# A change to a kernel

A Trainium2 kernel in Tile for eight cores. Each change is traced through the code before it is run; then its result is given, and at the end why.

## The inputs

From the reference program:

~~~python
kernel_name = 'mk_xattn_seq_d1_seqx_r2_51e4e8'
~~~

The reference program's inputs, by name, type and shape, before any split over the cores:

~~~text
x: bfloat16 [4, 2048, 640]
ctx_768: bfloat16 [4, 154, 384]
L0_xattn_Wq: bfloat16 [640, 640]
L0_xattn_Wk: bfloat16 [384, 640]
L0_xattn_Wv: bfloat16 [384, 640]
L0_xattn_Wq_ca: bfloat16 [4, 640]
L0_xattn_Wk_ca: bfloat16 [384, 640]
L0_xattn_Wv_ca: bfloat16 [384, 640]
L0_xattn_Wout: bfloat16 [640, 640]
L0_xattn_b_out: bfloat16 [640]
~~~

## The kernel

This version passes the check below.

~~~python
import ml_dtypes
import numpy as np
from concourse import mybir, bass
from concourse.libnrt import PhysicalAddress, get_dma_mask_from_physical, logical_to_physical_core_id
BATCH = ("core_a", "core_b")
F32 = mybir.dt.float32
BF = mybir.dt.bfloat16
ALU = mybir.AluOpType
AX = mybir.AxisListType
ACTF = mybir.ActivationFunctionType
H, NH, D, SK, CAD, S = 640, 8, 80, 150, 384, 2048
SC = float(1.0 / np.sqrt(80.0))
CQ = 193
PAIRS = [(j, h) for j in range(5) for h in range(NH) if max(128 * j, D * h) < min(128 * j + 128, D * h + D)]
JH = [[h for (jj, h) in PAIRS if jj == j] for j in range(5)]
JOFF = [PAIRS.index((j, JH[j][0])) for j in range(5)]
def input_shard_spec():
    return {"x": (BATCH, None, None), "ctx_768": (BATCH, None, None)}
def _consts():
    p = np.arange(128)
    m = np.zeros((128, 5, 8), np.float32)
    for j in range(5):
        for h in range(8):
            v = 128 * j + p - D * h
            m[:, j, h] = (v >= 0) & (v < D)
    mask2 = np.stack([((p // 4) % 8) == h for h in range(8)], 1).astype(np.float32)
    sel = np.zeros((128, 128), np.float32)
    for t in range(4):
        sel[t] = (p % 4) == t
    cb = np.concatenate([np.eye(128, dtype=np.float32), sel, m.reshape(128, 40), mask2], 1).astype(ml_dtypes.bfloat16)
    idx = np.linspace(0, CAD - 1, S).astype(np.int64)
    e = np.zeros((2, 98, 1024), np.float32)
    for half in range(2):
        for t in range(1024):
            w = t // 512
            c = idx[1024 * half + t] - 191 * half - 95 * w
            e[half, c, t] = 1.0
    return cb, e.astype(ml_dtypes.bfloat16)
def kernel(tc, ins, outs):
    nc = tc.nc
    out = outs[0]
    x, ctx = ins["x"], ins["ctx_768"]
    W = {k: ins["L0_xattn_" + k][:] if k == "b_out" else ins["L0_xattn_" + k][:, :] for k in ("Wq", "Wk", "Wv", "Wq_ca", "Wk_ca", "Wv_ca", "Wout", "b_out")}
    cb, e = _consts()
    id_d = nc.inline_tensor(np.eye(128, dtype=np.float32), name="const_i")
    cb_d = nc.inline_tensor(cb, name="const_b")
    e_d = nc.inline_tensor(e, name="const_e")
    pid = nc.sync.partition_id()
    half = nc.sync.snap(pid % 2)
    big = tc.sbuf_pool(name="big", bufs=1)
    work = tc.sbuf_pool(name="work", bufs=2)
    psA = tc.psum_pool(name="psA", bufs=2)
    psB = tc.psum_pool(name="psB", bufs=3)
    psU = tc.psum_pool(name="psU", bufs=1)
    with big as bp, work as wp, psA as pa, psB as pb, psU as pu:
        T = lambda shape, dt, name: bp.tile(shape, dt, name=name)
        NT = 8
        y = [T([128, H], BF, f"y{i}") for i in range(NT)]
        EN = mybir.EngineType
        early = tc.sbuf_pool(name="early", bufs=1)
        ep = early.__enter__()
        T2 = lambda shape, dt, name: ep.tile(shape, dt, name=name)
        ctx1 = T2([128, CAD], BF, "ctx1")
        ctx2 = T2([26, CAD], BF, "ctx2")
        can = T2([4, CAD], BF, "can")
        wqca = T2([4, H], BF, "wqca")
        cbt = T([128, cb.shape[1]], BF, "cbt")
        et = T([98, 1024], BF, "et")
        xT = T2([128, 5, S], BF, "xT")
        wq = T2([128, 5, H], BF, "wq")
        wqT = T2([128, 5, H], BF, "wqT")
        wk = T2([128, 3, H], BF, "wk")
        wv = T2([128, 3, H], BF, "wv")
        wkca = T2([128, 3, H], BF, "wkca")
        wvca = T2([128, 3, H], BF, "wvca")
        wo = T([128, 5, H], BF, "wo")
        xb = T([128, NT, H], BF, "xb")
        bb = T([128, H], BF, "bb")
        wz = T2([128, 512], BF, "wz")
        def wload(eng, t, w):
            eng.dma_start(out=t[:], in_=w.rearrange("(k p) f -> p k f", p=128))
        tok0 = [half * 1024, half * 1024 + 512, 1024 - half * 1024, 1536 - half * 1024]
        def xtload(g):
            nc.sync.dma_start_transpose(out=xT[:, :, 512 * g:512 * g + 512], in_=x[0, bass.ds(tok0[g], 512), :])
        manual = tc.manual_schedule(engines={EN.PE, EN.Activation, EN.DVE, EN.Pool, EN.SP})
        manual.__enter__()
        idf_t = T([128, 128], F32, "idf")
        idf = idf_t[:]
        nc.scalar.dma_start(out=cbt[:], in_=cb_d[:, :])
        nc.scalar.dma_start(out=wqca[:], in_=W["Wq_ca"])
        nc.scalar.dma_start(out=can[:], in_=ctx[0, 150:154, :])
        xtload(0)
        nc.scalar.dma_start(out=ctx1[:], in_=ctx[0, 0:128, :])
        nc.scalar.dma_start(out=ctx2[:], in_=ctx[0, 128:154, :])
        wload(nc.scalar, wq, W["Wq"])
        halfv = nc.vector.snap(nc.vector.partition_id() % 2)
        xtload(1)
        nc.sync.dma_start_transpose(out=wqT[:], in_=W["Wq"])
        xtload(2)
        xtload(3)
        nc.sync.dma_start(out=et[:], in_=e_d[bass.ds(half, 1), :, :].squeeze(0))
        nc.sync.dma_start(out=xb[:], in_=x[0, bass.ds(half * 1024, 1024), :].rearrange("(t p) f -> p t f", p=128))
        nc.sync.dma_start(out=idf, in_=id_d[:, :])
        nc.sync.dma_start(out=bb[:], in_=W["b_out"].partition_broadcast(128))
        wload(nc.sync, wo, W["Wout"])
        mask1 = cbt[:, 256:296].rearrange("p (j h) -> p j h", h=8)
        mask2 = cbt[:, 296:304]
        idb = cbt[:, 0:128]
        sel = cbt[0:4, 128:256]
        bank = lambda dt=F32, nm="pb": pb.tile([128, 512 if dt == F32 else 1024], dt, name="pb")
        nc.vector.memset(wz[:], 0.0)
        dummy = wp.tile([128, 1], F32, name="dummy")
        nc.scalar.activation(dummy[:], wz[:, 0:1], ACTF.Exp)
        encT = T2([128, 3, 288], BF, "encT")
        caT = T2([128, 3, 160], BF, "caT")
        xbt = T2([128, 16, 8, 32], BF, "xbt")
        vz = T([128, 10, 160], BF, "vz")
        pp = [T([128, 8, 160], BF, f"pp{i}") for i in range(2)]
        nc.gpsimd.memset(encT[:, :, 144:160], 0.0)
        nc.gpsimd.memset(caT[:], 0.0)
        nc.gpsimd.memset(xbt[:], 0.0)
        nc.gpsimd.memset(xbt[:, :, :, 24:25], 1.0)
        nc.gpsimd.memset(vz[:], 0.0)
        for t in pp:
            nc.gpsimd.memset(t[:, :, 150:160], 0.0)
        ps = bank()
        for i in range(8):
            nc.tensor.matmul(ps[:], wz[:, 0:128], wz[:], start=True, stop=True)
        ps = bank(BF)
        for j in range(5):
            nc.tensor.transpose(ps[:, 4 * j:4 * j + 4], wqca[:, 128 * j:128 * j + 128], idb[0:4, 0:4])
        wbd = T2([128, 5, 8, 4], BF, "wbd")
        nc.vector.tensor_tensor(
            wbd[:], ps[:, 0:20].rearrange("p (j t) -> p j t", t=4).unsqueeze(2).to_broadcast([128, 5, 8, 4]),
            mask1.unsqueeze(3).to_broadcast([128, 5, 8, 4]), ALU.mult)
        ps = bank()
        nc.tensor.matmul(ps[:, 0:CAD], sel, can[:], start=True, stop=True)
        psca = ps
        cabd = T2([128, 8, CQ], BF, "cabd")
        def cabuild(h0, h1):
            nc.vector.tensor_tensor(
                cabd[:, h0:h1], psca[:, bass.ds(halfv * 191, CQ)].unsqueeze(1).to_broadcast([128, h1 - h0, CQ]),
                mask2[:, h0:h1].unsqueeze(2).to_broadcast([128, h1 - h0, CQ]), ALU.mult)
        cabd2 = cabd[:].rearrange("p h c -> p (h c)")
        mu = T([128, 1], F32, "mu")
        kp = T([128, 4, 128], BF, "kp")
        qT = T([128, 5, 1024], BF, "qT")
        pca = {}
        def enctr():
            ps = bank(BF)
            ps3 = ps[:, 0:480].rearrange("p (k c) -> p k c", c=160)
            for k in range(3):
                nc.tensor.transpose(ps3[:, k, 0:128], ctx1[:, 128 * k:128 * k + 128], idb)
                nc.tensor.transpose(ps3[:, k, 128:154], ctx2[:, 128 * k:128 * k + 128], idb[0:26, 0:26])
            nc.vector.tensor_copy(encT[:, :, 0:150], ps3[:, :, 0:150])
            nc.vector.tensor_copy(caT[:, :, 150:154], ps3[:, :, 150:154])
            nc.vector.tensor_copy(encT[:, :, 160:288], encT[:, :, 0:128])
        def kprime(g):
            ps = bank()
            for k in range(5):
                for q in range(4):
                    nc.tensor.matmul(ps[32 * q:32 * q + 32, 0:128], wbd[:, k].rearrange("p h t -> p (h t)"),
                                     xT[:, k, 512 * g + 128 * q:512 * g + 128 * q + 128],
                                     start=(k == 0), stop=(k == 4), skip_group_check=True)
            if g == 0:
                for k in range(5):
                    for q in range(4):
                        nc.tensor.matmul(ps[32 * q:32 * q + 32, 128:129], wbd[:, k].rearrange("p h t -> p (h t)"),
                                         xT[:, k, 0:1], start=False, stop=(k == 4), skip_group_check=True)
                nc.vector.tensor_scalar(kp[:, g, :], ps[:, 0:128], ps[:, 128:129], SC, op0=ALU.subtract, op1=ALU.mult)
                nc.vector.tensor_copy(mu[:], ps[:, 128:129])
                return
            nc.vector.tensor_scalar(kp[:, g, :], ps[:, 0:128], mu[:], SC, op0=ALU.subtract, op1=ALU.mult)
        def quad(g, hp):
            if hp == 0:
                pca[g] = ep.tile([128, 4, 8 * CQ], BF, name="pca", bufs=3)
            t = pca[g]
            ss = [pa.tile([128, 2, 512], F32, name="s") for _ in range(2)]
            for q in range(4):
                nc.tensor.matmul(ss[q // 2][:, q % 2, 0:2 * CQ], kp[32 * q:32 * q + 32, g, :],
                                 cabd2[32 * q:32 * q + 32, 2 * CQ * hp:2 * CQ * hp + 2 * CQ], start=True, stop=True)
            for a in range(2):
                nc.scalar.activation(t[:, 2 * a:2 * a + 2, 2 * CQ * hp:2 * CQ * hp + 2 * CQ], ss[a][:, :, 0:2 * CQ], ACTF.Exp)
        def qproj(g, m, eng=None):
            ps = bank()
            for k in range(5):
                nc.tensor.matmul(ps[:], wq[:, k, 128 * m:128 * m + 128], xT[:, k, 512 * g:512 * g + 512],
                                 start=(k == 0), stop=(k == 4))
            if eng is None:
                nc.vector.tensor_copy(qT[:, m, 512 * g:512 * g + 512], ps[:])
            else:
                nc.scalar.copy(qT[:, m, 512 * g:512 * g + 512], ps[:])
        u = pu.tile([128, 512], F32, name="u")
        def xbproj(g):
            for a in range(2):
                ps = bank()
                p4 = ps[:].rearrange("p (t h x) -> p t h x", t=2, h=8)
                for t in range(2):
                    kt = 4 * g + 2 * a + t
                    for j in range(5):
                        n = len(JH[j])
                        nc.tensor.matmul(p4[:, t, JH[j][0]:JH[j][0] + n, 0:24], xT[:, j, 128 * kt:128 * kt + 128],
                                         bbk[:, JOFF[j]:JOFF[j] + n, :],
                                         start=(t == 0 and j == 0), stop=(j == 4), skip_group_check=True)
                nc.vector.tensor_copy(xbt[:, 4 * g + 2 * a:4 * g + 2 * a + 2, :, 0:24], p4[:, :, :, 0:24])
        def capv(g):
            for q in range(4):
                kt = 4 * g + q
                for h in range(8):
                    r = 32 * (h % 4)
                    nc.tensor.matmul(u[r:r + 32, CQ * (h // 4):CQ * (h // 4) + CQ], xbt[:, kt, h, :],
                                     pca[g][:, q, CQ * h:CQ * h + CQ],
                                     start=(kt == 0 and h < 4), stop=(kt == 15), skip_group_check=True)
        kb = T([128, 12, SK], BF, "kb")
        def kproj(j0, j1):
            ps = bank()
            for j in range(j0, j1):
                for k in range(3):
                    nc.tensor.matmul(ps[:, SK * (j - j0):SK * (j - j0) + SK], wk[:, k, 128 * j:128 * j + 128], encT[:, k, 0:SK],
                                     start=(j == j0 and k == 0), stop=(k == 2), skip_group_check=True)
            for j in range(j0, j1):
                n = len(JH[j])
                nc.vector.scalar_tensor_tensor(
                    kb[:, JOFF[j]:JOFF[j] + n, :], ps[:, SK * (j - j0):SK * (j - j0) + SK].unsqueeze(1).to_broadcast([128, n, SK]), SC,
                    mask1[:, j, JH[j][0]:JH[j][0] + n].unsqueeze(2).to_broadcast([128, n, SK]), op0=ALU.mult, op1=ALU.mult)
        k2 = T([128, 5, 4], F32, "k2")
        k2d = T([128, 5, 3], F32, "k2d")
        k2b = T([128, 5, 8, 3], BF, "k2b")
        bbk = T([128, 12, 24], BF, "bbk")
        def k2proj():
            ps = bank()
            pk = ps[:, 0:20].rearrange("p (j t) -> p j t", t=4)
            for j in range(5):
                for k in range(3):
                    nc.tensor.matmul(pk[:, j, :], wkca[:, k, 128 * j:128 * j + 128], caT[:, k, 150:154],
                                     start=(j == 0 and k == 0), stop=(k == 2), skip_group_check=True)
            nc.vector.tensor_scalar_mul(k2[:], pk, SC)
            nc.vector.tensor_tensor(k2d[:], k2[:, :, 0:3], k2[:, :, 3:4].to_broadcast([128, 5, 3]), ALU.subtract)
            nc.vector.tensor_tensor(k2b[:], k2d[:].unsqueeze(2).to_broadcast([128, 5, 8, 3]),
                                    mask1.unsqueeze(3).to_broadcast([128, 5, 8, 3]), ALU.mult)
        def bproj():
            ps = bank()
            pbm = ps[:, 0:120].rearrange("p (j x) -> p j x", x=24)
            for jo in range(5):
                for j in range(5):
                    nc.tensor.matmul(pbm[:, jo, :], wqT[:, j, 128 * jo:128 * jo + 128], k2b[:, j].rearrange("p h t -> p (h t)"),
                                     start=(jo == 0 and j == 0), stop=(j == 4), skip_group_check=True)
            for j in range(5):
                n = len(JH[j])
                nc.vector.tensor_tensor(
                    bbk[:, JOFF[j]:JOFF[j] + n, :], pbm[:, j, :].unsqueeze(1).to_broadcast([128, n, 24]),
                    mask1[:, j, JH[j][0]:JH[j][0] + n].unsqueeze(2).to_broadcast([128, n, 24]), ALU.mult)
        VC = [sorted({(128 * c) // 160, (128 * c + 127) // 160}) for c in range(10)]
        def vproj(cs, eng):
            ps = bank()
            off, cps = 0, []
            for c in cs:
                n = 80 * len(VC[c])
                st = (128 * c) % 160
                h0 = VC[c][0]
                for k in range(3):
                    nc.tensor.matmul(ps[:, off:off + n], encT[:, k, st:st + 128], wv[:, k, 80 * h0:80 * h0 + n],
                                     start=(c == cs[0] and k == 0), stop=(k == 2), skip_group_check=True)
                split = 160 - st if st else 128
                for i, h in enumerate(VC[c]):
                    lo, hi = (0, min(split, 128)) if i == 0 else (split, 128)
                    r = lo
                    while r < hi:
                        step = min(hi - r, {0: 128, 32: 32, 64: 64, 96: 32}[r])
                        cps.append((r, step, c, 80 * i, off + 80 * i))
                        r += step
                off += n
            for r, step, c, o, po in cps:
                if eng == "act":
                    nc.scalar.copy(vz[r:r + step, c, o:o + 80], ps[r:r + step, po:po + 80])
                else:
                    nc.vector.tensor_copy(vz[r:r + step, c, o:o + 80], ps[r:r + step, po:po + 80])
        v2 = T([128, 2, 4, 80], BF, "v2")
        def v2proj():
            for a in range(2):
                ps = bank()
                for k in range(3):
                    nc.tensor.matmul(ps[:, 0:320], caT[:, k, 26:154], wvca[:, k, 320 * a:320 * a + 320], start=(k == 0), stop=(k == 2))
                nc.vector.tensor_copy(v2[96:128, a].rearrange("p h d -> p (h d)"), ps[96:128, 0:320])
        def v2place():
            for h in range(4):
                c, r = divmod(160 * h + 150, 128)
                nc.sync.dma_start(out=vz[r:r + 4, c::5, 0:80], in_=v2[124:128, :, h, :])
        def warm(n):
            ps = bank()
            for i in range(n):
                nc.tensor.matmul(ps[:], wz[:, 0:128], wz[:], start=True, stop=True)
        p2e = T([128, NT, 8, 4], F32, "p2e")
        s4 = T([98, 2, 8, 4], F32, "s4")
        nc.vector.memset(s4[:], 0.0)
        def expand():
            ps = bank()
            for i in range(NT):
                nc.tensor.matmul(ps[:, 32 * i:32 * i + 32], et[:, 128 * i:128 * i + 128], p2[:, i // 4, :],
                                 start=(i == 0), stop=True, skip_group_check=True)
            nc.vector.tensor_copy(p2e[:].rearrange("p i h t -> p (i h t)"), ps[:, 0:256])
        st = {}
        def score(i, a):
            tk = slice(128 * i, 128 * i + 128)
            if a == 0:
                st[i] = dict(nm=wp.tile([128, 8], F32, name="nm"), l=wp.tile([128, 8], F32, name="l"), rl=wp.tile([128, 8], F32, name="rl"),
                             PT=wp.tile([128, 10, 128], BF, name="PT"), O=wp.tile([128, 8, 80], BF, name="O"), OT=wp.tile([128, 5, 128], BF, name="OT"))
            nm, l = st[i]["nm"], st[i]["l"]
            s = pa.tile([128, 2, 512], F32, name="s")
            for b in range(2):
                hp = 2 * a + b
                ops = []
                for j in range(5):
                    hs = [h for h in JH[j] if h // 2 == hp]
                    if hs:
                        ops.append((j, hs))
                ops.sort(key=lambda z: -len(z[1]))
                for n_, (j, hs) in enumerate(ops):
                    o = SK * (hs[0] - 2 * hp)
                    nc.tensor.matmul(s[:, b, o:o + SK * len(hs)], qT[:, j, tk],
                                     kb[:, PAIRS.index((j, hs[0])):PAIRS.index((j, hs[0])) + len(hs), :],
                                     start=(n_ == 0), stop=(n_ == len(ops) - 1), skip_group_check=True)
            nc.vector.tensor_reduce(nm[:, 4 * a:4 * a + 4], s[:, :, 0:300].rearrange("p b (h k) -> p b h k", k=SK), AX.X, ALU.max, negate=True)
            st[i][a] = s
        def expo(i, a):
            P, nm, l, s = pp[i % 2], st[i]["nm"], st[i]["l"], st[i][a]
            for k in range(4):
                h = 4 * a + k
                nc.scalar.activation(P[:, h, 0:SK], s[:, k // 2, SK * (k % 2):SK * (k % 2) + SK], ACTF.Exp,
                                     bias=nm[:, h:h + 1], accum_out=l[:, h:h + 1])
        def pca_(i, a):
            P, l = pp[i % 2], st[i]["l"]
            hs = slice(4 * a, 4 * a + 4)
            nc.gpsimd.tensor_tensor(P[:, hs, 150:154], p2e[:, i, hs, :], l[:, hs].unsqueeze(2).to_broadcast([128, 4, 4]), ALU.mult)
        def ptr(i, a):
            PT = st[i]["PT"]
            Pf = pp[i % 2][:].rearrange("p h k -> p (h k)")
            ps = bank(BF)
            for c in range(5):
                cc_ = 5 * a + c
                nc.tensor.transpose(ps[:, 128 * c:128 * c + 128], Pf[:, 128 * cc_:128 * cc_ + 128], idb)
            if a:
                nc.vector.tensor_copy(PT[:, 5:10, :].rearrange("p c t -> p (c t)"), ps[:, 0:640])
            else:
                nc.scalar.copy(PT[:, 0:5, :].rearrange("p c t -> p (c t)"), ps[:, 0:640])
        def pv(i, a):
            PT, O, rl, l = st[i]["PT"], st[i]["O"], st[i]["rl"], st[i]["l"]
            ps = bank()
            for c in range(5 * a, 5 * a + 5):
                n = 80 * len(VC[c])
                o = 80 * (VC[c][0] - 4 * a)
                nc.tensor.matmul(ps[:, o:o + n], PT[:, c, :], vz[:, c, 0:n], start=(c == 5 * a), stop=(c == 5 * a + 4), skip_group_check=True)
            if a == 0:
                nc.vector.reciprocal(rl[:], l[:])
            nc.vector.tensor_tensor(O[:, 4 * a:4 * a + 4, :], ps[:, 0:320].rearrange("p (h d) -> p h d", d=80),
                                    rl[:, 4 * a:4 * a + 4].unsqueeze(2).to_broadcast([128, 4, 80]), ALU.mult)
        def otr(i):
            O, OT = st[i]["O"], st[i]["OT"]
            Of = O[:].rearrange("p h d -> p (h d)")
            ps = bank(BF)
            for j in range(5):
                nc.tensor.transpose(ps[:, 128 * j:128 * j + 128], Of[:, 128 * j:128 * j + 128], idb)
            nc.vector.tensor_copy(OT[:].rearrange("p c t -> p (c t)"), ps[:, 0:640])
        def wout(i, a):
            OT = st[i]["OT"]
            ps = pu.tile([128, 512], F32, name="u") if a else bank()
            for j in range(5):
                nc.tensor.matmul(ps[:, 0:320], OT[:, j, :], wo[:, j, 320 * a:320 * a + 320], start=(j == 0), stop=(j == 4))
            nc.vector.tensor_tensor(y[i][:, 320 * a:320 * a + 320], ps[:, 0:320], xb[:, i, 320 * a:320 * a + 320], ALU.add)
        warm(1)
        cabuild(0, 2)
        kprime(0)
        warm(2)
        quad(0, 0)
        cabuild(2, 4)
        cabuild(4, 6)
        cabuild(6, 8)
        wload(nc.scalar, wkca, W["Wk_ca"])
        enctr()
        warm(2)
        quad(0, 1)
        wload(nc.scalar, wk, W["Wk"])
        qproj(0, 0)
        quad(0, 2)
        wload(nc.scalar, wvca, W["Wv_ca"])
        qproj(0, 1)
        quad(0, 3)
        wload(nc.scalar, wv, W["Wv"])
        kprime(1)
        qproj(0, 2)
        quad(1, 0)
        qproj(0, 3)
        quad(1, 1)
        k2proj()
        qproj(0, 4)
        quad(1, 2)
        bproj()
        qproj(1, 0)
        quad(1, 3)
        xbproj(0)
        kprime(2)
        qproj(1, 1)
        quad(2, 0)
        capv(0)
        kproj(0, 3)
        quad(2, 1)
        xbproj(1)
        v2proj()
        quad(2, 2)
        capv(1)
        kprime(3)
        kproj(3, 5)
        quad(2, 3)
        xbproj(2)
        vproj((3, 4), "dve")
        quad(3, 0)
        vproj((8, 9), "dve")
        capv(2)
        quad(3, 1)
        xbproj(3)
        vproj((0, 1, 2), "dve")
        quad(3, 2)
        nc.gpsimd.tensor_tensor(xb[:], xb[:], bb[:].unsqueeze(1).to_broadcast([128, NT, H]), ALU.add)
        qproj(1, 2)
        quad(3, 3)
        vproj((5, 6, 7), "act")
        v2place()
        score(0, 0)
        capv(3)
        us = [T2([128, CQ], F32, f"us{a}") for a in range(2)]
        rl2 = T([98, 2, 8], F32, "rl2")
        prod = T2([98, 2, 8, 24], F32, "prod")
        m2 = T([98, 2, 8], F32, "m2")
        e4 = T([98, 2, 8, 4], F32, "e4")
        l2 = T([98, 2, 8], F32, "l2")
        p2 = T([98, 2, 32], BF, "p2")
        nc.vector.tensor_copy(us[0][:], u[:, 0:CQ])
        nc.scalar.copy(us[1][:], u[:, CQ:2 * CQ])
        expo(0, 0)
        score(0, 1)
        tp = pb.tile([128, 512], F32, name="pb")
        for a in range(2):
            for w in range(2):
                nc.tensor.transpose(tp[0:98, 256 * w + 128 * a:256 * w + 128 * a + 128], us[a][:, 95 * w:95 * w + 98], idf)
        tv = tp[0:98, :].rearrange("p (w h x) -> p w h x", w=2, h=8)
        nc.vector.reciprocal(rl2[:], tv[:, :, :, 24])
        nc.vector.tensor_tensor(prod[:], tv[:, :, :, 0:24], rl2[:].unsqueeze(3).to_broadcast([98, 2, 8, 24]), ALU.mult)
        nc.vector.tensor_reduce(s4[:, :, :, 0:3], prod[:].rearrange("p w h (y t) -> p w y t h", t=3), AX.X, ALU.add)
        nc.vector.tensor_reduce(m2[:], s4[:], AX.X, ALU.max)
        nc.vector.tensor_tensor(e4[:], s4[:], m2[:].unsqueeze(3).to_broadcast([98, 2, 8, 4]), ALU.subtract)
        expo(0, 1)
        nc.scalar.activation(e4[:], e4[:], ACTF.Exp)
        qproj(1, 3, "act")
        score(1, 0)
        qproj(1, 4, "act")
        expo(1, 0)
        nc.vector.tensor_reduce(l2[:], e4[:], AX.X, ALU.add)
        nc.vector.reciprocal(l2[:], l2[:])
        nc.vector.tensor_tensor(p2[:].rearrange("p w (h t) -> p w h t", t=4), e4[:], l2[:].unsqueeze(3).to_broadcast([98, 2, 8, 4]), ALU.mult)
        expand()
        pca_(0, 0)
        pca_(0, 1)
        early.__exit__(None, None, None)
        late = tc.sbuf_pool(name="late", bufs=1)
        lp = late.__enter__()
        evA = [lp.tile([128, 3, H], BF, name=f"evA{i}") for i in range(NT)]
        evB = [lp.tile([128, 4, H], BF, name=f"evB{i}") for i in range(NT)]
        ov = out.rearrange("b (h t p) f -> p t (b h) f", h=2, p=128)
        with tc.collective(replica_groups=[list(range(8))], shared_outs=[t[:] for t in evA + evB], sems=2 * NT) as cc:
            def send(i, c0, c1, sA, sB):
                for arm in tc.SwitchCoreId([EN.Pool], n=512):
                    rank = arm.logical % 8
                    tgt = logical_to_physical_core_id(arm.logical - rank, arm.node_id_4, trn_type="TRN2")
                    pa_ = PhysicalAddress.from_phys(tgt)
                    if rank == 0:
                        if i == 0:
                            cc.wait_entry_barrier(synchronizes=[t[:] for t in evA + evB])
                        cc.wait_inc(sA, 3 * 16, acquire=[evA[i][:, :, c0:c1]])
                        cc.wait_inc(sB, 4 * 8, acquire=[evB[i][:, :, c0:c1]])
                    else:
                        dst = evA[i][:, rank - 1, c0:c1] if rank < 4 else evB[i][:, rank - 4, c0:c1]
                        cc.remote_dma(dst, y[i][:, c0:c1], remote_sem=sA if rank < 4 else sB, pid=pa_.pnc, routing_id=pa_.rid,
                                      dma_engine_mask=get_dma_mask_from_physical(arm.pa.phys, tgt))
                nc.sync.dma_start(out=ov[:, i, 0, c0:c1], in_=y[i][:, c0:c1], cond=(pid == 0))
                nc.sync.dma_start(out=ov[:, i, 1:4, c0:c1], in_=evA[i][:, :, c0:c1], cond=(pid == 0))
                nc.sync.dma_start(out=ov[:, i, 4:8, c0:c1], in_=evB[i][:, :, c0:c1], cond=(pid == 0))
            for i in range(NT + 1):
                n, m = i + 1 < NT, i >= 1
                if n and i:
                    score(i + 1, 0)
                if i < NT:
                    ptr(i, 0)
                if n:
                    if i:
                        expo(i + 1, 0)
                    pca_(i + 1, 0)
                if i < NT:
                    ptr(i, 1)
                if m:
                    otr(i - 1)
                if n:
                    score(i + 1, 1)
                    expo(i + 1, 1)
                    pca_(i + 1, 1)
                if i < NT:
                    pv(i, 0)
                    pv(i, 1)
                if m:
                    wout(i - 1, 0)
                    wout(i - 1, 1)
                    send(i - 1, 0, 640, cc.sems[2 * i - 2], cc.sems[2 * i - 1])
        manual.__exit__(None, None, None)
        late.__exit__(None, None, None)
~~~

## The check

Each version is built for the chip and then run in the instruction-level simulator with its race detector on. The run must end, and the outputs must be finite and agree with the reference within bounds. A version can fail by a data race, a semaphore race, a deadlock, NaN or inf, wrong values, a read of memory that it has not written, or a refusal by the build. The simulator fills memory that was never written with NaN and refuses most reads of bytes that still belong to an earlier tile. Tile gives a tile its slot at its first write; tiles of one tag take their slots in the order in which the code first writes them, while other ready work may be reordered; a deadlock over slots is found when the kernel is built.

## Change 1, to the kernel above

~~~diff
--- before.py
+++ after.py
@@ -42,7 +42,8 @@
     x, ctx = ins["x"], ins["ctx_768"]
     W = {k: ins["L0_xattn_" + k][:] if k == "b_out" else ins["L0_xattn_" + k][:, :] for k in ("Wq", "Wk", "Wv", "Wq_ca", "Wk_ca", "Wv_ca", "Wout", "b_out")}
     cb, e = _consts()
-    id_d = nc.inline_tensor(np.eye(128, dtype=np.float32), name="const_i")
+    grp = np.repeat(np.eye(32, dtype=np.float32), 4, axis=0)
+    id_d = nc.inline_tensor(np.concatenate([np.eye(128, dtype=np.float32), grp], 1), name="const_i")
     cb_d = nc.inline_tensor(cb, name="const_b")
     e_d = nc.inline_tensor(e, name="const_e")
     pid = nc.sync.partition_id()
@@ -84,8 +85,8 @@
             nc.sync.dma_start_transpose(out=xT[:, :, 512 * g:512 * g + 512], in_=x[0, bass.ds(tok0[g], 512), :])
         manual = tc.manual_schedule(engines={EN.PE, EN.Activation, EN.DVE, EN.Pool, EN.SP})
         manual.__enter__()
-        idf_t = T([128, 128], F32, "idf")
-        idf = idf_t[:]
+        idf_t = T([128, 160], F32, "idf")
+        idf = idf_t[:, 0:128]
         nc.scalar.dma_start(out=cbt[:], in_=cb_d[:, :])
         nc.scalar.dma_start(out=wqca[:], in_=W["Wq_ca"])
         nc.scalar.dma_start(out=can[:], in_=ctx[0, 150:154, :])
@@ -100,7 +101,7 @@
         xtload(3)
         nc.sync.dma_start(out=et[:], in_=e_d[bass.ds(half, 1), :, :].squeeze(0))
         nc.sync.dma_start(out=xb[:], in_=x[0, bass.ds(half * 1024, 1024), :].rearrange("(t p) f -> p t f", p=128))
-        nc.sync.dma_start(out=idf, in_=id_d[:, :])
+        nc.sync.dma_start(out=idf_t[:], in_=id_d[:, :])
         nc.sync.dma_start(out=bb[:], in_=W["b_out"].partition_broadcast(128))
         wload(nc.sync, wo, W["Wout"])
         mask1 = cbt[:, 256:296].rearrange("p (j h) -> p j h", h=8)
@@ -367,6 +368,53 @@
             for j in range(5):
                 nc.tensor.matmul(ps[:, 0:320], OT[:, j, :], wo[:, j, 320 * a:320 * a + 320], start=(j == 0), stop=(j == 4))
             nc.vector.tensor_tensor(y[i][:, 320 * a:320 * a + 320], ps[:, 0:320], xb[:, i, 320 * a:320 * a + 320], ALU.add)
+        LIMIT = 60.0
+        camax = T2([128, 1], F32, "camax")
+        kmax = T2([128, 1], F32, "kmax")
+        okf = T2([1, 2], F32, "okf")
+        oki = T2([1, 1], mybir.dt.int32, "oki")
+        def guard():
+            nc.vector.tensor_reduce(kmax[:], kp[:].rearrange("p g k -> p (g k)"), AX.X, ALU.max, apply_absolute_value=True)
+            nc.vector.tensor_tensor(kmax[:], kmax[:], camax[:], ALU.mult)
+            ps = bank()
+            nc.tensor.matmul(ps[0:1, 0:32], kmax[:], idf_t[:, 128:160], start=True, stop=True)
+            nc.vector.tensor_reduce(okf[:, 0:1], ps[0:1, 0:32], AX.X, ALU.max)
+            nc.vector.tensor_scalar(oki[:], okf[:, 0:1], LIMIT, None, op0=ALU.is_le)
+        mx4 = T2([98, 4], F32, "mx4")
+        mx1 = T2([98, 1], F32, "mx1")
+        nmB = T2([98, 2, 128], BF, "nmB")
+        pex = T2([128, CQ], BF, "pex")
+        cah = T2([128, CQ], BF, "cah")
+        kpg = T2([128, 128], BF, "kpg")
+        xbh = T2([128, 4, 32], BF, "xbh")
+        def exact(tp):
+            tph = tp[0:98, :].rearrange("p (w h x) -> p w h x", w=2, h=8)
+            with tc.For_i(0, 8) as h:
+                nc.vector.tensor_copy(cah[:], cabd[:, bass.ds(h, 1), :].squeeze(1))
+                for w in range(2):
+                    for q in range(4):
+                        ps = bank()
+                        nc.tensor.matmul(ps[0:98, :], cah[32 * q:32 * q + 32, 95 * w:95 * w + 98],
+                                         kp[32 * q:32 * q + 32].rearrange("p g k -> p (g k)"), start=True, stop=True)
+                        nc.vector.tensor_reduce(mx4[:, q:q + 1], ps[0:98, :], AX.X, ALU.max)
+                    nc.vector.tensor_reduce(mx1[:], mx4[:], AX.X, ALU.max, negate=True)
+                    nc.vector.tensor_copy(nmB[:, w, :], mx1[:].to_broadcast([98, 128]))
+                acc = bank()
+                nc.tensor.matmul(acc[0:98, 0:64], wz[:, 0:98], wz[:, 0:64], start=True, stop=False, skip_group_check=True)
+                with tc.For_i(0, 4) as g:
+                    nc.vector.tensor_copy(kpg[:], kp[:, bass.ds(g, 1), :].squeeze(1))
+                    nc.vector.tensor_copy(xbh[:], xbt[:, bass.ds(g * 4, 4), bass.ds(h, 1), :].squeeze(2))
+                    for q in range(4):
+                        ps = bank()
+                        nc.tensor.matmul(ps[:, 0:CQ], kpg[32 * q:32 * q + 32, :], cah[32 * q:32 * q + 32, :],
+                                         start=True, stop=False, skip_group_check=True)
+                        nc.tensor.matmul(ps[:, 0:98], nmB[:, 0, :], idb[0:98, 0:98], start=False, stop=False, skip_group_check=True)
+                        nc.tensor.matmul(ps[:, 98:CQ], nmB[:, 1, :], idb[0:98, 3:98], start=False, stop=True, skip_group_check=True)
+                        nc.scalar.activation(pex[:], ps[:, 0:CQ], ACTF.Exp)
+                        for w in range(2):
+                            nc.tensor.matmul(acc[0:98, 32 * w:32 * w + 32], pex[:, 95 * w:95 * w + 98], xbh[:, q, :],
+                                             start=False, stop=False, skip_group_check=True)
+                nc.vector.tensor_copy(tph[:, :, bass.ds(h, 1), :].squeeze(2), acc[0:98, 0:64].rearrange("p (w x) -> p w x", w=2))
         warm(1)
         cabuild(0, 2)
         kprime(0)
@@ -375,6 +423,7 @@
         cabuild(2, 4)
         cabuild(4, 6)
         cabuild(6, 8)
+        nc.vector.tensor_reduce(camax[:], psca[:, 0:CAD], AX.X, ALU.max, apply_absolute_value=True)
         wload(nc.scalar, wkca, W["Wk_ca"])
         enctr()
         warm(2)
@@ -412,6 +461,7 @@
         kproj(3, 5)
         quad(2, 3)
         xbproj(2)
+        guard()
         vproj((3, 4), "dve")
         quad(3, 0)
         vproj((8, 9), "dve")
@@ -422,11 +472,13 @@
         quad(3, 2)
         nc.gpsimd.tensor_tensor(xb[:], xb[:], bb[:].unsqueeze(1).to_broadcast([128, NT, H]), ALU.add)
         qproj(1, 2)
+        ok = nc.values_load(oki[:], engines=[EN.PE, EN.Activation, EN.DVE, EN.Pool, EN.SP], skip_runtime_bounds_check_because="0/1 flag, only compared")
         quad(3, 3)
         vproj((5, 6, 7), "act")
         v2place()
         score(0, 0)
         capv(3)
+        expo(0, 0)
         us = [T2([128, CQ], F32, f"us{a}") for a in range(2)]
         rl2 = T([98, 2, 8], F32, "rl2")
         prod = T2([98, 2, 8, 24], F32, "prod")
@@ -435,13 +487,16 @@
         l2 = T([98, 2, 8], F32, "l2")
         p2 = T([98, 2, 32], BF, "p2")
         nc.vector.tensor_copy(us[0][:], u[:, 0:CQ])
-        nc.scalar.copy(us[1][:], u[:, CQ:2 * CQ])
-        expo(0, 0)
+        nc.vector.tensor_copy(us[1][:], u[:, CQ:2 * CQ])
         score(0, 1)
-        tp = pb.tile([128, 512], F32, name="pb")
+        tp = pu.tile([128, 512], F32, name="u")
         for a in range(2):
             for w in range(2):
                 nc.tensor.transpose(tp[0:98, 256 * w + 128 * a:256 * w + 128 * a + 128], us[a][:, 95 * w:95 * w + 98], idf)
+        with tc.If(ok >= 1, preferred_fallthrough_block=False) as safe:
+            pass
+        with safe.Else():
+            exact(tp)
         tv = tp[0:98, :].rearrange("p (w h x) -> p w h x", w=2, h=8)
         nc.vector.reciprocal(rl2[:], tv[:, :, :, 24])
         nc.vector.tensor_tensor(prod[:], tv[:, :, :, 0:24], rl2[:].unsqueeze(3).to_broadcast([98, 2, 8, 24]), ALU.mult)
~~~

### Trace

1. The diff, hunk by hunk.
 - `grp` [128,32] is appended to `const_i`, so `id_d` is [128,160] fp32.
 - `idf_t` grows to [128,160], and `idf` is its first 128 columns.
 - The DMA now fills all of `idf_t`.
 - New early tiles are `camax`, `kmax`, `okf`, `oki`, `mx4`, `mx1`, `nmB`, `pex`, `cah`, `kpg`, `xbh`. New functions are `guard()` and `exact(tp)`.
 - `camax` is reduced from `psca` after `cabuild(6, 8)`.
 - `guard()` comes after `xbproj(2)`.
 - `values_load` of `oki` on five engines comes before `quad(3,3)`.
 - `expo(0, 0)` moves before the `us` copies, and `us[1]` moves from ACT to DVE.
 - `tp` moves from tag "pb" to tag "u", followed by an If with an empty body and an Else that runs `exact(tp)`.

2. Constant and DMA. `np.repeat(np.eye(32), 4, axis=0)` is [128,32], so the concatenation is [128,160], equal to the tile. `nc.sync.dma_start(out=idf_t[:], in_=id_d[:, :])` writes every column before either reader. The transposes still get a [128,128] identity. Closed.

3. Space. Early growth is about 2 KiB: `nmB` 512 B, `pex` and `cah` 386 B each, `kpg` and `xbh` 256 B each, the rest tens of bytes. The old total is about 59 KB (big) + 108 KB (early) + 10 KB (work), roughly 177 KB, far below the 208 KiB the Trainium skill's SBUF page gives as usable. PSUM is unchanged: 2×2 banks (s) + 3 (pb) + 1 (u) = 8.

4. `camax`. It reads `psca[:, 0:CAD]`, and `nc.tensor.matmul(ps[:, 0:CAD], sel, can[:], ...)` wrote exactly those 384 columns on 128 partitions. Does the longer life of `psca` block a pb slot? The read follows three DVE reads of the same tile and waits on nothing PE issues later. A PE tile that needs that slot waits for this one reduce, whose predecessors on DVE need only `kprime(0)`, earlier on PE. There is no cycle.

5. `guard()` inputs. `kp[:]` has four g slices. Code order is kprime(0), kprime(1), kprime(2), then kprime(3) ahead of `kproj(3, 5)`, and `guard()` comes after `xbproj(2)`. All 512 columns are written on DVE before the reduce. `kmax` and `camax` both start at partition 0, so the DVE two-input quadrant rule holds.

6. `guard()` matmul. lhsT `kmax` [128,1] and rhs `idf_t[:, 128:160]` [128,32] are both fp32, with output [1,32]. Partition p = 32q+4h+t goes to p//4 = 8q+h, so each of the 32 sums covers the four t of one (q,h). That is a valid bound on |score|. `okf[:, 0:1]` is written and then read; `okf[:, 1]` is neither. `oki` is int32 with 0 or 1, in SBUF. A NaN is not expected from finite inputs.

7. `values_load`. Does the register load wait on something later? PE reaches it after the guard matmul. DVE's write of `oki` depends on that matmul and on DVE work ahead of it. ACT, Pool and SP only wait forward. All five engines hold `ok`, so a branch that all must take has its operand. No cycle is visible. The builder's exact form of this call is not shown.

8. Moved `expo(0, 0)`. It needs `nm` from the reduce in `score(0, 0)`, which precedes it, and it writes `pp[0]`, whose columns 150:160 were memset. ACT no longer reads `u`. For the s tag, `score(0, 1)` takes one of the two slots after the quad(3,3) Exp calls, which precede `expo(0, 0)` on ACT. Closed.

9. `tp` in tag "u" with bufs=1. `u` is last accessed by the two DVE copies into `us`. PE's transposes need `us` anyway, and `tp` gets the bank only after those copies. DVE's copies wait on `capv(3)`, earlier on PE. The next user is `wout(0, 1)`, after `tv` is read by the reciprocal and `prod`. Those DVE reads depend on nothing from `wout`. Three slots of pb are then free for `exact`. Closed.

10. Are all bytes of `tp` written? Four transposes write columns 256w+128a .. +128: 0, 256, 128, 384. All 512 columns on partitions 0–97 are covered. `u` has every row group and 386 columns written by `capv`.

11. Else branch, pb slots. In the w/q loops one `ps` is live at a time, with up to three rotating. Then `acc` is live over the g loop, with `ps` rotating in the other two slots: q=0, 1, 2, 3 need only the Exp of an earlier trip. `acc`'s matmul waits on Exp of the same trip. No cycle at h=0, a middle h or h=7.

12. Else branch, shapes. First pass: `cah[32q.., 95w:95w+98]` gives M=98 with 512 kp columns, one full bank. With w=1 the columns are 95..192, and `cah` has 193. `mx4` has q=0..3 all written before `mx1`. `nmB[:, 0, :]` [98,128] against `idb[0:98, 0:98]` yields columns 0..97. `idb[0:98, 3:98]` is 95 wide, matching 98..192, and maps column c to row c−95 of w=1. Correct.

13. Else branch, accumulation. `start=True` on `ps[:, 0:CQ]` sets bits on 193 columns, and the two following matmuls add. Do a 32-row tile and a 98-row tile collide in one bank? The skill's PSUM page reports collisions for different row tiles of one tiling mode. Here the 98-row operand spans partitions 0–97, so it shares rows with each 32q strip, including q=3 at 96. Matmuls sharing those rows cannot run side by side in the same sub-arrays. What a checker says about mixed modes is not printed. It matters at run time only if a core takes Else.

14. `acc`: the zero matmul with start clears the bank and sets bits on 64 columns. Then, per (g,q,w), `pex` columns 95w.. against `xbh[:, q, :]` add. `xbh` takes kt = 4g+q, which is the `capv` pairing. No matmul has stop=True; `last_mm` has no observable effect by the skill, and `skip_group_check=True` is set. The final copy writes `tph[:, :, h, :]`, i.e. 256w+32h+x, matching the transposed layout (128a + 32(h%4) = 32h). The writes are 4-byte fp32. The subtracted maximum cancels in `tv[..24]`.

15. Either branch leaves `tp` with valid data: on the safe path the transposes, otherwise the overwrite. DVE orders its own overwrite ahead of `nc.vector.reciprocal(rl2[:], ...)` through Tile's tracked dependency. Tiles read in Else (`wz`, `cabd`, `xbt`, `kp`, `cbt`) live until at least `early.__exit__`, which is later.

16. Control flow. `safe.Else()` directly follows the If. `h` and `g` are used on DVE access patterns only. Nested dynamic loops consume registers, but just two levels. Whether If with an empty body and loops is accepted inside `manual_schedule` is not settled by the printed lines. `SwitchCoreId` already branches inside it.

17. Weighing. No certain fault was found. The riskiest new access is `tp` reusing the single "u" bank, closed because `tp` gets the bank only after `nc.vector.tensor_copy(us[1][:], u[:, CQ:2 * CQ])`, the last read of `u`. Residual risk lies in a builder refusal or hang around the conditional block. The forecast is a pass.

Verdict before the run: it passes the check (chance of passing: 76 in 100).

### Result

The version passed the check.

## Why change 1 passed

A near version deadlocked:

~~~text
concourse.bass_interp.DeadlockException: Deadlock detected!
Tile pb_1013 (needed by I-999, BassTileLoopBlock from kernel.py::404) is waiting for a slot of tag 'pb' (without tag= or offset=, a tile's tag is its name) of pool 'psB' (bufs=3); only 2 of that tag's slots are held (by pb_950, pb_997), but this control-flow block can't start until as many are free as its body uses.
If the tiles on a line above must be live at the same time, raise bufs= for their tag or give some of them another tag.
Core 0, ins I-1041, InstTensorCopy from kernel.py::417 deadlocked waiting for instruction I-1039, InstMatmult from kernel.py::415 to complete in instruction I-1041
[cut]
~~~

From that version to this one:

~~~diff
--- before.py
+++ after.py
@@ -473,5 +473,5 @@
         nc.gpsimd.tensor_tensor(xb[:], xb[:], bb[:].unsqueeze(1).to_broadcast([128, NT, H]), ALU.add)
         qproj(1, 2)
-        ok = nc.values_load(oki[:], engines=[EN.PE, EN.Activation, EN.DVE], skip_runtime_bounds_check_because="0/1 flag, only compared")
+        ok = nc.values_load(oki[:], engines=[EN.PE, EN.Activation, EN.DVE, EN.Pool, EN.SP], skip_runtime_bounds_check_because="0/1 flag, only compared")
         quad(3, 3)
         vproj((5, 6, 7), "act")
@@ -490,5 +490,5 @@
         nc.vector.tensor_copy(us[1][:], u[:, CQ:2 * CQ])
         score(0, 1)
-        tp = pb.tile([128, 512], F32, name="pb")
+        tp = pu.tile([128, 512], F32, name="u")
         for a in range(2):
             for w in range(2):
~~~

The riskiest place is slot space in `psB` (bufs=3) inside `exact`. While `acc = bank()` is live, `with tc.For_i(0, 4) as g` starts a block whose body takes `ps = bank()` on each q.

The near message gives the rule: a control-flow block "can't start until as many are free as its body uses". It shows two of three slots held, `pb_950` and `pb_997`. By the code these are likely `tp`, which the later `tv` reads keep alive, and `acc`. One free slot was not enough for the loop block I-999, so the InstTensorCopy of I-1041, likely the copy of `acc` into `tph`, waited for a matmul in that body.

In this version `tp = pu.tile([128, 512], F32, name="u")` takes `tp` out of that tag. Only `acc` is held, two slots are free, and the build and run went through. The single `u` bank can be given up because both `us` copies read it before the transposes, and its next user, `wout(0, 1)`, comes after the `tv` reads.

The near version also loads `ok` on three engines instead of five; the message does not name that, and no run shows it alone. The printed result does not say whether the simulator took the Else arm.

The trace in hindsight. Steps 9 and 11 decided it: `tp` in `u` leaves three pb slots, and `acc` leaves two for the g loop. They argued from slot counts and dependencies; that a whole loop block must have its slots available before it starts is missing.

False, step 4: "follows three DVE reads of the same tile". Four precede it: `cabuild(0, 2)`, `(2, 4)`, `(4, 6)` and `(6, 8)`; the closure stands.

Step 16's doubt about an empty If and loops inside `manual_schedule` is settled for the build; for the simulator the loops are settled only if the Else arm was taken. Step 13's mixed row tiles on the chip stay open. Step 7 rested on the unprinted form of `values_load`.

To carry over. When a dynamic loop or branch is added in Tile, count the slots of each tag held by tiles that are live across it and that its body does not use, as `tp` was for the g loop in the near version, and check that enough remain for the block to start.
